# A change to a kernel

A Trainium2 kernel in Tile for eight cores. Each change is traced through the code before it is run; then its result is given, and at the end why.

## The inputs

From the reference program:

~~~python
kernel_name = 'mk_prb_d1_jaxref_r8_ab6775'
_drawn_inputs = setup_float32
def setup_float32(seed: int=0):
    np.random.seed(seed)
    _w = jnp.asarray
    def _L0_attn_setup():
        import jax, jax.numpy as jnp
        import numpy as np
        NUM_HEADS = 16
        PAD_ID = 0.0
        key = jax.random.key(0)
        ks = jax.random.split(key, 9)
        B, T, C = (2, 256, 128)
        x = jax.random.normal(ks[0], (B, T, C), dtype=jnp.float32)
        lim = (6.0 / (C + C)) ** 0.5
        def w(k):
            return jax.random.uniform(k, (C, C), dtype=jnp.float32, minval=-lim, maxval=lim)
        def b(k):
            return jax.random.uniform(k, (C,), dtype=jnp.float32)
        return {'x': x, 'wq_w': w(ks[1]), 'wq_b': b(ks[2]), 'wk_w': w(ks[3]), 'wk_b': b(ks[4]), 'wv_w': w(ks[5]), 'wv_b': b(ks[6]), 'wo_w': w(ks[7]), 'wo_b': b(ks[8])}
    _L0_attn_in = _L0_attn_setup()
    def _L0_ffn_setup():
        import jax, jax.numpy as jnp
        import numpy as np
        N_EXP = 8
        TOP_K = 2
        CAPACITY_FACTOR = 1.25
        key = jax.random.key(0)
        ks = jax.random.split(key, 5)
        B, T, D = (4, 128, 128)
        H = 4 * D
        E = N_EXP
        x = jax.random.normal(ks[0], (B, T, D), jnp.float32)
        gate_w = jax.random.normal(ks[1], (D, E), jnp.float32) * 0.02
        c_fc = jax.random.normal(ks[2], (E, D, H), jnp.float32) * 0.02
        fc_bias = jnp.zeros((E, 1, H), jnp.float32)
        c_proj = jax.random.normal(ks[3], (E, H, D), jnp.float32) * 0.02
        proj_bias = jnp.zeros((E, 1, D), jnp.float32)
        return dict(x=x, gate_w=gate_w, c_fc=c_fc, fc_bias=fc_bias, c_proj=c_proj, proj_bias=proj_bias)
    _L0_ffn_in = _L0_ffn_setup()
    _d = {'L0_attn_x': _L0_attn_in['x'], 'L0_attn_wq_w': _L0_attn_in['wq_w'], 'L0_attn_wq_b': _L0_attn_in['wq_b'], 'L0_attn_wk_w': _L0_attn_in['wk_w'], 'L0_attn_wk_b': _L0_attn_in['wk_b'], 'L0_attn_wv_w': _L0_attn_in['wv_w'], 'L0_attn_wv_b': _L0_attn_in['wv_b'], 'L0_attn_wo_w': _L0_attn_in['wo_w'], 'L0_attn_wo_b': _L0_attn_in['wo_b'], 'L0_ffn_gate_w': _L0_ffn_in['gate_w'], 'L0_ffn_c_fc': _L0_ffn_in['c_fc'], 'L0_ffn_fc_bias': _L0_ffn_in['fc_bias'], 'L0_ffn_c_proj': _L0_ffn_in['c_proj'], 'L0_ffn_proj_bias': _L0_ffn_in['proj_bias']}
    _x0 = _d['L0_attn_x']
    _d['L0_attn_x'] = jax.random.normal(jax.random.fold_in(jax.random.key(0), 1), (8, 512, 128), dtype=_x0.dtype)
    del _x0
    return _d
def setup_float32(seed=0):
    import zlib
    import numpy as np
    out = dict(_drawn_inputs(seed))
    spreads = {'L0_ffn_fc_bias': (0.0, 0.625), 'L0_ffn_proj_bias': (0.0, 0.1)}
    factors = {'L0_attn_wk_b': 8.0}
    for name, (base, spread) in spreads.items():
        noise = np.random.default_rng([zlib.crc32(name.encode()), seed]).standard_normal(out[name].shape)
        drawn = base * np.exp(spread * noise) if base else spread * noise
        out[name] = jnp.asarray(drawn.astype(out[name].dtype))
    for name, factor in factors.items():
        out[name] = (out[name] * factor).astype(out[name].dtype)
    return out
def setup_inputs():
    return {k: jnp.asarray(v).astype(jnp.bfloat16) for k, v in setup_float32(0).items()}
~~~

## The kernel

This version passes the check below.

~~~python
from contextlib import ExitStack
import numpy as np
import concourse.bass as bass
import concourse.tile as tile
from concourse import mybir
from concourse.libnrt import (
    PhysicalAddress,
    get_dma_mask_from_physical,
    logical_to_physical_core_id,
)
F32 = mybir.dt.float32
BF = mybir.dt.bfloat16
U32 = mybir.dt.uint32
F16 = mybir.dt.float16
ALU = mybir.AluOpType
ACTF = mybir.ActivationFunctionType
AX = mybir.AxisListType
ET = mybir.EngineType
GROUPS = [list(range(8))]
ALL = ("core_a", "core_b", "hbm")
C0 = 192
HC = C0 // 2
NS = 8 * C0
def input_shard_spec():
    return {"L0_attn_x": (ALL, None, None)}
def b3(ap, shape, pat, **kw):
    return ap.rearrange(pat, **kw).to_broadcast(shape)
def kernel(tc, ins, outs):
    nc = tc.nc
    x = ins["L0_attn_x"]
    out = outs[0]
    CAP = 1280.0
    SCALE = 8 ** -0.5
    V_ = nc.vector
    G_ = nc.gpsimd
    A_ = nc.scalar
    T_ = nc.tensor
    lt = np.zeros((8, 8), np.float32)
    for p in range(8):
        lt[p, :p] = 1.0
    lt_dram = nc.inline_tensor(lt, name="lt_tab")
    yd = nc.dram_tensor("yd", [NS, 128], BF)
    with (
        tc.sbuf_pool(name="const", bufs=1) as cp,
        tc.sbuf_pool(name="work", bufs=1) as wp,
        tc.sbuf_pool(name="pp", bufs=5) as pp,
        tc.psum_pool(name="psS", bufs=2) as psS,
        tc.psum_pool(name="psV", bufs=1) as psV,
        tc.psum_pool(name="psM", bufs=1) as psM,
        tc.psum_pool(name="psG", bufs=2) as psG,
        tc.manual_schedule(),
        ExitStack() as stack,
    ):
        Y = wp.tile([HC, 16, 128], BF, name="Y")
        Yg = wp.tile([128, 2, 4, 128], BF, name="Yg")
        xgT = wp.tile([128, NS], BF, name="xgT")
        fin = [wp.tile([128, 256], BF, name=f"fin{h}") for h in range(2)]
        acc = wp.tile([128, 4, 128], F32, name="acc")
        NG = 13
        units = [("x", n) for n in range(NG)] + [("g", e) for e in range(8)] + [("x", n) for n in range(NG, 32)]
        live = {}
        hs = {}
        pvs = {}
        def pre_unit(u):
            if u >= len(units):
                return
            kind, n = units[u]
            S = psS.tile([128, 4, 256], F32, name="S", tag="S")
            live[u] = [S, None]
            if kind == "x":
                j, g, kt = n // 8, n % 8 // 4, n % 4
                for i in range(2):
                    if j < 2:
                        q_ = QM[:, :, 128 * j:128 * (j + 1)]
                    else:
                        q_ = QM[:, :, 256:512].rearrange("c i (b p) -> c i b p", p=128)[:, :, :, 64 * (j - 2):64 * (j - 1)]
                    T_.matmul(S[:, 2 * i:2 * i + 2, :].rearrange("p a b -> p (a b)"),
                              lhsT=KM[2 * g + i][:, 128 * kt:128 * (kt + 1)], rhs=q_, start=True, stop=True)
            else:
                for t in range(4):
                    T_.matmul(S[:, t, 0:C0], lhsT=W1[:, n, t:512:4], rhs=xgT[:, C0 * n:C0 * (n + 1)],
                              start=True, stop=True)
        def act_unit(u):
            kind, n = units[u]
            S = live[u][0]
            if kind == "x":
                P = pp.tile([128, 8, 128], BF, name="P", tag="P")
                A_.activation(P[:].rearrange("p h q -> p (h q)"), S[:].rearrange("p a b -> p (a b)"), ACTF.Exp, scale=SCALE)
            else:
                P = pp.tile([128, 4, C0], BF, name="H", tag="H")
                A_.activation(P[:], S[:, :, 0:C0], ACTF.Gelu)
            live[u][1] = P
        def post_unit(u):
            kind, n = units[u]
            P = live.pop(u)[1]
            if kind == "x":
                j, g, kt = n // 8, n % 8 // 4, n % 4
                if n % 8 == 0:
                    pvs[j] = psV.tile([128, 16, 9], F32, name="pv", tag="pv")
                for i in range(8):
                    h = 8 * g + i
                    T_.matmul(pvs[j][:, h, :], lhsT=P[:, i, :], rhs=V[:, kt, h, :],
                              start=(n % 8 == 0 and i == 0), stop=(kt == 3), skip_group_check=True)
            else:
                hs[n] = P
        def y_half(q):
            n, hf = q // 2, q % 2
            if q % 4 == 0:
                pvs["y"] = psG.tile([HC, 4, 128], F32, name="y", tag="g")
            y = pvs["y"]
            for t in range(4):
                T_.matmul(y[:, q % 4, :], lhsT=hs[n][:, t, HC * hf:HC * (hf + 1)], rhs=W2[:, n, t, :],
                          start=(t == 0), stop=(t == 3))
            if q % 4 == 3:
                e2 = n // 2
                V_.tensor_tensor(Y[:, 4 * e2:4 * e2 + 4, :].rearrange("p (e f) d -> p e f d", f=2),
                                 y[:].rearrange("p (e f) d -> p e f d", f=2),
                                 b3(pb[:, 2 * e2:2 * e2 + 2, :], [HC, 2, 2, 128], "p e (o d) -> p e o d", o=1), op=ALU.add)
                nc.sync.dma_start(out=yd[4 * HC * e2:4 * HC * (e2 + 1), :].rearrange("(c p) d -> p c d", p=HC),
                                  in_=Y[:, 4 * e2:4 * e2 + 4, :])
        ot = {}
        def fin1(j, half=2):
            pv = pvs[j]
            if half != 1:
                ot[j] = wp.tile([128, 16, 8], BF, name=f"o{j}")
            sl = [slice(0, 8), slice(8, 16), slice(0, 16)][half]
            n = sl.stop - sl.start
            rec = wp.tile([128, 16], F32, name=f"rec{j}{half}")
            V_.reciprocal(rec[:, sl], pv[:, sl, 8])
            V_.tensor_tensor(ot[j][:, sl, :], pv[:, sl, 0:8], b3(rec[:, sl], [128, n, 8], "p (h o) -> p h o", o=1), op=ALU.mult)
        def fin2(j):
            pso = psM.tile([128, 128], BF, name="pso", tag="m")
            T_.transpose(pso[:], ot[j][:].rearrange("p h d -> p (h d)"), ident[:])
            oT = wp.tile([128, 128], BF, name=f"oT{j}")
            V_.tensor_scalar(oT[:], pso[:], colsT[:, 1:2], None, op0=ALU.add)
            ot[j] = oT
        def fin3(j):
            psa = psM.tile([128, 256], F32, name="psa", tag="m")
            if j < 2:
                T_.matmul(psa[:, 0:128], lhsT=ot[j][:], rhs=WT[:, 3, :], start=True, stop=True)
                V_.tensor_tensor(acc[:, j, :], acc[:, j, :], psa[:, 0:128], op=ALU.add)
            else:
                sl = slice(64 * (j - 2), 64 * (j - 1))
                for b in range(2):
                    T_.matmul(psa[sl, 128 * b:128 * (b + 1)], lhsT=ot[j][:, 64 * b:64 * (b + 1)], rhs=WT[:, 3, :],
                              start=True, stop=True)
                V_.tensor_tensor(fin[1][sl, :], acc[sl, 2:4, :].rearrange("p j d -> p (j d)"), psa[sl, :], op=ALU.add)
        eps = cp.tile([128, 1], F32, name="eps")
        V_.memset(eps[:], 1e-5)
        ones = cp.tile([128, 128], BF, name="ones")
        V_.memset(ones[:], 1.0)
        eps4 = cp.tile([128, 4], F32, name="eps4")
        V_.memset(eps4[:], 1e-5)
        mhalf = cp.tile([128, 4], F32, name="mhalf")
        V_.memset(mhalf[:], -0.5)
        scr = cp.tile([128, 1], F32, name="scr")
        A_.activation(scr[:], eps[:], ACTF.Exp)
        KM = [wp.tile([128, 512], BF, name=f"KM{r}") for r in range(4)]
        QM = wp.tile([128, 4, 512], BF, name="QM")
        V_.memset(KM[0][:], 0.0)
        V_.memset(KM[1][:], 0.0)
        outbuf = [cp.tile([128, 8, 256], BF, name=f"outbuf{h}") for h in range(2)]
        V_.memset(outbuf[0][:], 0.0)
        ones1 = cp.tile([1, 128], F32, name="ones1")
        V_.memset(ones1[:], 1.0)
        ident = cp.tile([128, 128], BF, name="ident")
        G_.memset(ident[:], 0.0)
        G_.affine_select(out=ident[:], in_=ident[:], compare_op=ALU.not_equal, fill=1.0, base=0,
                         pattern=[[-1, 128]], channel_multiplier=1)
        hm = cp.tile([128, 16], F32, name="hm")
        G_.memset(hm[:], 1.0)
        G_.affine_select(out=hm[:], in_=hm[:], compare_op=ALU.is_ge, fill=0.0, base=0,
                         pattern=[[-8, 16]], channel_multiplier=1)
        G_.affine_select(out=hm[:], in_=hm[:], compare_op=ALU.is_ge, fill=0.0, base=7,
                         pattern=[[8, 16]], channel_multiplier=-1)
        hm4 = cp.tile([128, 4], F32, name="hm4")
        V_.tensor_reduce(hm4[:], hm[:].rearrange("p (r i) -> p i r", i=4), axis=AX.X, op=ALU.add)
        hx = cp.tile([128, 4, 128], BF, name="hx")
        G_.tensor_copy(hx[:], b3(hm4[:], [128, 4, 128], "p (h o) -> p h o", o=1))
        X = cp.tile([128, 4, 128], BF, name="X")
        nc.sync.dma_start(out=X[:], in_=x[:, :, :].rearrange("a (p j) c -> p (a j) c", j=4))
        W4 = [cp.tile([128, 128], BF, name=f"W4{i}") for i in range(4)]
        colb = cp.tile([128, 2], BF, name="colb")
        gw = cp.tile([128, 8], BF, name="gw")
        nc.sync.dma_start(out=W4[0][:], in_=ins["L0_attn_wq_w"][:, :])
        nc.sync.dma_start(out=W4[1][:], in_=ins["L0_attn_wk_w"][:, :])
        nc.sync.dma_start(out=colb[:, 0:1], in_=ins["L0_attn_wq_b"][:].rearrange("(c o) -> c o", o=1))
        nc.sync.dma_start(out=W4[2][:], in_=ins["L0_attn_wv_w"][:, :])
        nc.sync.dma_start(out=gw[:], in_=ins["L0_ffn_gate_w"][:, :])
        nc.sync.dma_start(out=W4[3][:], in_=ins["L0_attn_wo_w"][:, :])
        nc.sync.dma_start(out=colb[:, 1:2], in_=ins["L0_attn_wv_b"][:].rearrange("(c o) -> c o", o=1))
        W1 = cp.tile([128, 8, 512], BF, name="W1")
        W1b = cp.tile([128, 8, 512], BF, name="W1b")
        nc.sync.dma_start(out=W1[127:128, :, :], in_=ins["L0_ffn_fc_bias"][:, :, :].rearrange("e o h -> o e h"))
        for h in range(2):
            sl = slice(4 * h, 4 * h + 4)
            nc.sync.dma_start(out=W1[0:127, sl, :], in_=ins["L0_ffn_c_fc"][sl, 0:127, :].rearrange("e d h -> d e h"))
            nc.sync.dma_start(out=W1b[0:127, sl, :],
                              in_=ins["L0_ffn_c_fc"][sl, 127:128, :].rearrange("e o h -> o e h").broadcast_to([127, 4, 512]))
        px = psS.tile([128, 2, 512], F32, name="px", tag="S")
        pst = psV.tile([128, 4, 128], BF, name="pst", tag="pv")
        pK = psG.tile([128, 512], F32, name="pK", tag="g")
        psw = psG.tile([128, 4, 128], BF, name="psw", tag="g")
        pA = psM.tile([128, 128], F32, name="pA", tag="m")
        st = wp.tile([128, 4, 6], F32, name="st")
        mv = wp.tile([128, 4, 2], F32, name="mv")
        rstd = wp.tile([128, 4], F32, name="rstd")
        ve = wp.tile([128, 4], F32, name="ve")
        xn = wp.tile([128, 4, 128], BF, name="xn")
        xT = wp.tile([128, 512], BF, name="xT")
        xnT = wp.tile([128, 512], BF, name="xnT")
        qT = wp.tile([128, 512], BF, name="qT")
        colsT = cp.tile([128, 2], F32, name="colsT")
        WT = cp.tile([128, 4, 128], BF, name="WT")
        S48 = [128, 4, 8]
        S248 = [128, 2, 4, 8]
        pre = wp.tile(S248, F32, name="pre")
        psg = px[:, 1, 0:40].rearrange("p (j e) -> p j e", e=8)
        def rpow(a, b):
            G_.tensor_tensor(ve[:, a:b], mv[:, a:b, 1], eps4[:, a:b], op=ALU.add)
            G_.tensor_tensor(rstd[:, a:b], ve[:, a:b], mhalf[:, a:b], op=ALU.pow)
        def warmup(n, o=pK):
            for _ in range(n):
                T_.matmul(o[:, 0:128], lhsT=ones[:], rhs=ones[:], start=True, stop=True)
        def qmask(i, a, b):
            V_.tensor_scalar(QM[:, i, a:b], qT[:, a:b], hm4[:, i:i + 1], None, op0=ALU.mult)
        def kmask(r):
            G_.tensor_copy(KM[r][32 * r:32 * r + 32, :], kb[32 * r:32 * r + 32, :])
        def norm(j, eng=V_):
            eng.tensor_scalar(xn[:, j, :], X[:, j, :], mv[:, j, 0:1], rstd[:, j:j + 1],
                              op0=ALU.subtract, op1=ALU.mult)
            if j < 3:
                T_.transpose(pst[:, j, :], xn[:, j, :], ident[:])
        warmup(17)
        for j in range(4):
            T_.matmul(px[:, 0, 128 * j:128 * (j + 1)], lhsT=X[:, j, :], rhs=ident[:], start=True, stop=True)
        for i in range(2):
            T_.transpose(psw[:, i, :], W4[i][:], ident[:])
        warmup(8)
        V_.bn_stats(st[:, 0, :], X[:, 0, :])
        V_.bn_aggr(mv[:, 0, :], st[:, 0, :])
        rpow(0, 1)
        A_.copy(WT[:, 0:2, :], psw[:, 0:2, :])
        for j in range(1, 4):
            V_.bn_stats(st[:, j, :], X[:, j, :])
        for j in range(1, 4):
            V_.bn_aggr(mv[:, j, :], st[:, j, :])
        rpow(1, 4)
        norm(0)
        T_.transpose(psw[:, 2, :], W4[2][:], ident[:])
        warmup(2)
        A_.copy(xT[:], px[:, 0, :])
        V_.tensor_copy(colsT[:, 0:1], colb[:, 0:1])
        V_.tensor_copy(xnT[:, 0:128], pst[:, 0, :])
        T_.matmul(pK[:, 0:128], lhsT=WT[:, 1, :], rhs=xnT[:, 0:128], start=True, stop=True)
        T_.matmul(pA[:], lhsT=WT[:, 0, :], rhs=xnT[:, 0:128], start=True, stop=True)
        for j in range(4):
            T_.matmul(psg[:, j, :], lhsT=xT[:, 128 * j:128 * (j + 1)], rhs=gw[:], start=True, stop=True)
        T_.matmul(psg[:, 4, :], lhsT=ones[:], rhs=gw[:], start=True, stop=True)
        for r in range(2):
            A_.copy(KM[r][32 * r:32 * r + 32, 0:128], pK[32 * r:32 * r + 32, 0:128])
        A_.copy(WT[:, 2, :], psw[:, 2, :])
        V_.memset(pre[:, :, 0, :], 0.0)
        norm(1)
        V_.tensor_scalar(qT[:, 0:128], pA[:], colsT[:, 0:1], None, op0=ALU.add)
        norm(2)
        norm(3, G_)
        T_.transpose(pst[:, 3, :], xn[:, 3, :], ident[:])
        V_.tensor_tensor(QM[:, :, 0:128], b3(qT[:, 0:128], [128, 4, 128], "p (o q) -> p o q", o=1), hx[:], op=ALU.mult)
        pre_unit(0)
        lg = wp.tile(S48, F32, name="lg")
        V_.tensor_copy(lg[:], psg[:, 4:5, :].to_broadcast(S48))
        V_.tensor_copy(xnT[:, 128:512], pst[:, 1:4, :].rearrange("p a b -> p (a b)"))
        T_.matmul(pK[:, 128:512], lhsT=WT[:, 1, :], rhs=xnT[:, 128:512], start=True, stop=True)
        km = wp.tile([128, 4], F32, name="km")
        V = wp.tile([128, 4, 16, 9], BF, name="V")
        V_.tensor_tensor(km[:], X[:, :, 0], mv[:, :, 0], op=ALU.not_equal)
        V_.tensor_tensor(lg[:], lg[:], mv[:, :, 0:1].to_broadcast(S48), op=ALU.mult)
        V_.tensor_tensor(lg[:], psg[:, 0:4, :], lg[:], op=ALU.subtract)
        for r in range(2):
            V_.tensor_copy(KM[r][32 * r:32 * r + 32, 128:256], pK[32 * r:32 * r + 32, 128:256])
        warmup(8, pA)
        pre_unit(1)
        T_.transpose(psw[:, 3, :], W4[3][:], ident[:])
        kb = wp.tile([128, 512], BF, name="kb")
        V_.tensor_copy(kb[:], pK[:])
        for r in range(2):
            V_.tensor_copy(KM[r][32 * r:32 * r + 32, 256:512], kb[32 * r:32 * r + 32, 256:512])
        V_.tensor_copy(WT[:, 3, :], psw[:, 3, :])
        V_.tensor_copy(V[:, :, :, 8], b3(km[:], [128, 4, 16], "p (j o) -> p j o", o=1))
        psv = psG.tile([128, 4, 128], F32, name="psv", tag="g")
        for j in range(4):
            T_.matmul(psv[:, j, :], lhsT=xnT[:, 128 * j:128 * (j + 1)], rhs=WT[:, 2, :], start=True, stop=True)
        def vcols():
            V_.tensor_scalar(V[:, 0, :, 0:8], psv[:, 0, :].rearrange("p (h d) -> p h d", d=8),
                             km[:, 0:1], None, op0=ALU.mult)
            V_.tensor_tensor(V[:, 1:4, :, 0:8], psv[:, 1:4, :].rearrange("p j (h d) -> p j h d", d=8),
                             b3(km[:, 1:4], [128, 3, 16, 8], "p (j h d) -> p j h d", h=1, d=1), op=ALU.mult)
        def route_q():
            psq = psM.tile([128, 384], F32, name="psq", tag="m")
            T_.matmul(psq[:], lhsT=WT[:, 0, :], rhs=xnT[:, 128:512], start=True, stop=True)
            V_.tensor_scalar(qT[:, 128:512], psq[:], colsT[:, 0:1], None, op0=ALU.add)
        upper = cp.tile([128, 128], BF, name="upper")
        G_.affine_select(out=upper[:], in_=ones[:], compare_op=ALU.is_gt, fill=0.0, base=0,
                         pattern=[[1, 128]], channel_multiplier=-1)
        iota8 = cp.tile([128, 8], F32, name="iota8")
        G_.iota(iota8[:], pattern=[[1, 8]], base=0, channel_multiplier=0, allow_small_or_imprecise_dtypes=True)
        rowno = cp.tile([128, C0], F16, name="rowno")
        G_.iota(rowno[:], pattern=[[1, C0]], base=1, channel_multiplier=0, allow_small_or_imprecise_dtypes=True)
        bo = cp.tile([128, 128], BF, name="bo")
        nc.sync.dma_start(out=bo[:], in_=ins["L0_attn_wo_b"][:].rearrange("(o c) -> o c", o=1).broadcast_to([128, 128]))
        W2 = cp.tile([128, 8, 4, 128], BF, name="W2")
        nc.sync.dma_start(out=W2[:], in_=ins["L0_ffn_c_proj"][:, :, :].rearrange("e (p t) d -> p e t d", t=4))
        pb = cp.tile([HC, 8, 128], BF, name="pb")
        nc.sync.dma_start(out=pb[:], in_=ins["L0_ffn_proj_bias"][:, :, :].rearrange("e o d -> o e d").broadcast_to([HC, 8, 128]))
        pid = nc.sync.partition_id()
        ltm = cp.tile([128, 8], F32, name="ltm")
        nc.sync.dma_start(out=ltm[:], in_=lt_dram[bass.ds(pid, 1), :].broadcast_to([128, 8]))
        m8 = wp.tile([128, 4, 8], F32, name="m8")
        i8 = wp.tile([128, 4, 8], U32, name="i8")
        i8f = wp.tile([128, 2, 4], F32, name="i8f")
        oh = wp.tile(S248, F32, name="oh")
        tot = wp.tile([128, 2, 8], BF, name="tot")
        lower = wp.tile([128, 2, 8], F32, name="lower")
        mine = wp.tile([1, 16], F32, name="mine")
        slot = wp.tile([128, 2, 4], F32, name="slot")
        vk = wp.tile([128, 2, 4], F32, name="vk")
        gidx = wp.tile([128, 2, 4], U32, name="gidx")
        xs = wp.tile([128, 4, 128], BF, name="xs")
        G = wp.tile([128, 4, NS], BF, name="G")
        ohs = wp.tile(S48, F32, name="ohs")
        rsel = wp.tile(S48, F32, name="rsel")
        every = wp.tile([1, 8, 16], F32, name="every")
        dl = wp.tile([128, 4], F32, name="dl")
        ed = wp.tile([128, 4], F32, name="ed")
        wk = wp.tile([128, 2, 4], F32, name="wk")
        wf = wp.tile([128, 2, 4], F32, name="wf")
        for r in (2, 3):
            G_.memset(KM[r][:], 0.0)
        def w1_bias(t):
            sl = slice(2 * t, 2 * t + 2)
            G_.tensor_tensor(W1[0:127, sl, :], W1[0:127, sl, :], W1b[0:127, sl, :], op=ALU.subtract)
        G_.tensor_copy(xs[:], xn[:])
        G_.memset(xs[:, :, 127:128], 1.0)
        kmask(2)
        kmask(3)
        w1_bias(0)
        w1_bias(1)
        G_.memset(outbuf[1][:], 0.0)
        w1_bias(2)
        w1_bias(3)
        def route_a():
            vcols()
            for j in range(4):
                V_.max(m8[:, j, :], lg[:, j, :])
            V_.tensor_tensor(dl[:], m8[:, :, 1], m8[:, :, 0], op=ALU.subtract)
            V_.tensor_tensor(dl[:], dl[:], rstd[:], op=ALU.mult)
            for j in range(4):
                V_.max_index(i8[:, j, :], m8[:, j, :], lg[:, j, :])
            V_.tensor_copy(i8f[:].rearrange("p k j -> p j k"), i8[:, :, 0:2])
            V_.tensor_tensor(oh[:], b3(iota8[:], S248, "p (a b e) -> p a b e", a=1, b=1),
                             b3(i8f[:], S248, "p k (j o) -> p k j o", o=1), op=ALU.is_equal)
            V_.tensor_copy(pre[:, :, 1, :], oh[:, :, 0, :])
            V_.tensor_tensor(pre[:, :, 2, :], oh[:, :, 0, :], oh[:, :, 1, :], op=ALU.add)
            V_.tensor_tensor(pre[:, :, 3, :], pre[:, :, 2, :], oh[:, :, 2, :], op=ALU.add)
            V_.tensor_tensor(tot[:], pre[:, :, 3, :], oh[:, :, 3, :], op=ALU.add)
        def route_b():
            psc = psM.tile([128, 2, 16], F32, name="psc", tag="m")
            T_.matmul(psc[:, 0, :], lhsT=upper[:], rhs=tot[:].rearrange("p k e -> p (k e)"), start=True, stop=True)
            T_.matmul(psc[:, 1, :], lhsT=ones[:], rhs=tot[:].rearrange("p k e -> p (k e)"), start=True, stop=True)
            V_.tensor_copy(lower[:], psc[:, 0, :].rearrange("p (k e) -> p k e", k=2))
            V_.tensor_copy(mine[:], psc[0:1, 1, :])
            V_.tensor_tensor(pre[:], pre[:], b3(lower[:], S248, "p k (o e) -> p k o e", o=1), op=ALU.add)
            qmask(0, 128, 256)
            a48 = wp.tile(S48, F32, name="a48")
            V_.tensor_tensor(a48[:], pre[:, 0], pre[:, 1], op=ALU.add)
            V_.tensor_tensor(ohs[:], oh[:, 0], oh[:, 1], op=ALU.add)
            qmask(1, 128, 256)
            V_.scalar_tensor_tensor(rsel[:], a48[:], 1.0, ohs[:], op0=ALU.add, op1=ALU.mult)
            qmask(2, 128, 256)
            qmask(3, 128, 256)
        def route_c():
            tmp2 = wp.tile(S248, F32, name="tmp2")
            V_.tensor_tensor(tmp2[:], oh[:], b3(rsel[:], S248, "p (o j) e -> p o j e", o=1), op=ALU.mult)
            V_.tensor_reduce(vk[:], tmp2[:], axis=AX.X, op=ALU.add)
            V_.scalar_tensor_tensor(slot[:], i8f[:], float(C0), vk[:], op0=ALU.mult, op1=ALU.add)
            V_.tensor_scalar(vk[:], vk[:], float(C0), None, op0=ALU.is_le)
            V_.scalar_tensor_tensor(gidx[:], slot[:], 1.0, vk[:], op0=ALU.subtract, op1=ALU.mult)
        def hot(t, js=range(4)):
            for j in js:
                for e in (2 * t, 2 * t + 1):
                    V_.tensor_scalar(G[:, j, C0 * e:C0 * (e + 1)], rowno[:], rsel[:, j, e:e + 1], None, op0=ALU.is_equal)
        def moe_in(t, js):
            n = 2 * C0
            for j in js:
                if j == 0:
                    pvs["xg"] = psG.tile([128, n], F32, name=f"psxg{t}", tag="g")
                T_.matmul(pvs["xg"][:], lhsT=xs[:, j, :], rhs=G[:, j, n * t:n * (t + 1)], start=(j == 0), stop=(j == 3))
                if j == 3:
                    V_.tensor_copy(xgT[:, n * t:n * (t + 1)], pvs["xg"][:])
        def exchange(cc):
            inc = cc.remote_dma_broadcast_einops(every[:], mine[:], remote_sem=cc.sems[3], repeat="R p f -> S p R f")
            cc.wait_inc(cc.sems[3], inc, acquire=[every[:]])
            G_.tensor_tensor(acc[:], X[:], b3(bo[:], [128, 4, 128], "p (o c) -> p o c", o=1), op=ALU.add)
        def weights_a():
            A_.activation(ed[:], dl[:], ACTF.Exp)
        def weights_b():
            V_.tensor_scalar(wk[:, 1, :], ed[:], 1.0, None, op0=ALU.add)
            V_.reciprocal(wk[:, 0, :], wk[:, 1, :])
            V_.tensor_tensor(wk[:, 1, :], wk[:, 0, :], ed[:], op=ALU.mult)
            pse = psM.tile([128, 8, 16], F32, name="pse", tag="m")
            T_.matmul(pse[:].rearrange("p r e -> p (r e)"), lhsT=ones1[:], rhs=every[:].rearrange("p r e -> p (r e)"),
                      start=True, stop=True)
            cnt = wp.tile([128, 8, 16], F32, name="cnt")
            V_.tensor_tensor(cnt[:], pse[:], b3(ltm[:], [128, 8, 16], "p (r o) -> p r o", o=1), op=ALU.mult)
            base = wp.tile([128, 2, 8], F32, name="base")
            V_.tensor_reduce(base[:].rearrange("p k e -> p (k e)"), cnt[:].rearrange("p r e -> p e r"), axis=AX.X, op=ALU.add)
            tot1 = wp.tile([128, 8], F32, name="tot1")
            V_.tensor_reduce(tot1[:], pse[:, :, 0:8].rearrange("p r e -> p e r"), axis=AX.X, op=ALU.add)
            V_.tensor_tensor(base[:, 1, :], base[:, 1, :], tot1[:], op=ALU.add)
            V_.tensor_tensor(pre[:], pre[:], b3(base[:], S248, "p k (o e) -> p k o e", o=1), op=ALU.add)
            keep = wp.tile(S248, F32, name="keep")
            V_.tensor_scalar(keep[:], pre[:], CAP, None, op0=ALU.is_lt)
            V_.tensor_tensor(keep[:], keep[:], oh[:], op=ALU.mult)
            V_.tensor_reduce(wf[:], keep[:], axis=AX.X, op=ALU.add)
            V_.tensor_tensor(wf[:], wf[:], wk[:], op=ALU.mult)
            V_.tensor_tensor(wf[:], wf[:], vk[:], op=ALU.mult)
        def gather():
            for j in range(4):
                for k in range(2):
                    G_.indirect_dma_start(Yg[:, k, j, :], None, yd[:, :],
                                          bass.IndirectOffsetOnAxis(gidx[:, k, j:j + 1], 0))
        def combine(j, last):
            V_.scalar_tensor_tensor(acc[:, j, :], Yg[:, 0, j, :], wf[:, 0, j:j + 1], acc[:, j, :], op0=ALU.mult, op1=ALU.add)
            o_ = fin[j // 2][:, 128 * (j % 2):128 * (j % 2 + 1)] if last else acc[:, j, :]
            V_.scalar_tensor_tensor(o_, Yg[:, 1, j, :], wf[:, 1, j:j + 1], acc[:, j, :], op0=ALU.mult, op1=ALU.add)
        def ship(h):
            b = min(h, 1)
            sl = [slice(0, 128), slice(0, 64), slice(64, 128)][h]
            for arm in tc.SwitchCoreId([ET.Pool], n=256):
                r = arm.logical % 8
                src = logical_to_physical_core_id(arm.logical, arm.node_id_4, trn_type="TRN2")
                dst = logical_to_physical_core_id(arm.logical - r, arm.node_id_4, trn_type="TRN2")
                pa = PhysicalAddress.from_phys(dst)
                cc.remote_dma(outbuf[b][sl, r, :], fin[b][sl, :], remote_sem=cc.sems[h], pid=pa.pnc,
                              routing_id=arm.pa.rid, dma_engine_mask=get_dma_mask_from_physical(src, dst))
                if r == 0:
                    n = 0
                    for rr in range(8):
                        s2 = logical_to_physical_core_id(arm.logical + rr, arm.node_id_4, trn_type="TRN2")
                        n += bin(get_dma_mask_from_physical(s2, dst)).count("1")
                    cc.wait_inc(cc.sems[h], n, acquire=[outbuf[b][sl, :, :]])
            ov = out[:, :, :].rearrange("r (p q) c -> p r (q c)", p=128)
            nc.sync.dma_start(out=ov[sl, :, 256 * b:256 * (b + 1)], in_=outbuf[b][sl, :, :])
        route_a()
        cc = stack.enter_context(tc.collective(replica_groups=GROUPS, sems=4,
                                               shared_outs=[every[:], outbuf[0][:], outbuf[1][:]]))
        xu = {n: u for u, (k, n) in enumerate(units) if k == "x"}
        gu = {n: u for u, (k, n) in enumerate(units) if k == "g"}
        hooks = {}
        def at(u, f, *a):
            hooks.setdefault(u, []).append((f, a))
        at(1, route_q)
        at(3, route_b)
        at(4, lambda: V_.tensor_copy(colsT[:, 1:2], colb[:, 1:2]))
        at(4, exchange, cc)
        at(5, hot, 0)
        at(6, hot, 1, (0, 1))
        at(7, fin1, 0)
        at(7, moe_in, 0, (0,))
        at(8, hot, 1, (2, 3))
        at(8, moe_in, 0, (1,))
        at(9, moe_in, 0, (2, 3))
        at(9, hot, 2)
        at(10, moe_in, 1, (0, 1))
        at(11, moe_in, 1, (2, 3))
        at(11, hot, 3, (0, 1))
        at(12, moe_in, 2, range(4))
        at(12, hot, 3, (2, 3))
        at(14, moe_in, 3, (0, 1))
        at(15, moe_in, 3, (2, 3))
        at(15, lambda: [qmask(i, 256, 512) for i in range(4)])
        at(13, fin2, 0)
        at(14, fin3, 0)
        at(6, weights_a)
        at(gu[2], route_c)
        at(xu[15], fin1, 1)
        at(xu[15] + 2, fin2, 1)
        at(xu[15] + 3, fin3, 1)
        at(xu[23], fin1, 2)
        at(xu[23] + 2, fin2, 2)
        at(xu[15] + 4, weights_b)
        last = len(units) - 1
        at(last - 5, combine, 0, True)
        at(last - 4, combine, 1, True)
        at(last - 4, ship, 0)
        at(last - 3, fin1, 3, 0)
        at(last - 3, combine, 2, False)
        at(last - 2, combine, 3, False)
        at(last - 2, fin3, 2)
        at(last - 1, ship, 1)
        q = 0
        for u, n in enumerate((0, 0, 1, 1, 2, 2, 2, 4, 2, 1, 1)):
            for _ in range(n):
                at(gu[0] + u, y_half, q)
                q += 1
        at(gu[7] + 3, gather)
        for u in range(len(units)):
            act_unit(u)
            pre_unit(u + 2)
            post_unit(u)
            for f, a_ in hooks.get(u, []):
                f(*a_)
        fin1(3, 1)
        fin2(3)
        fin3(3)
        ship(2)
~~~

## The check

Each version is built for the chip and then run in the instruction-level simulator with its race detector on. The run must end, and the outputs must be finite and agree with the reference within bounds. A version can fail by a data race, a semaphore race, a deadlock, NaN or inf, wrong values, a read of memory that it has not written, or a refusal by the build. The simulator fills memory that was never written with NaN and refuses most reads of bytes that still belong to an earlier tile. Tile gives a tile its slot at its first write; tiles of one tag take their slots in the order in which the code first writes them, while other ready work may be reordered; a deadlock over slots is found when the kernel is built. The race detector takes semaphore waits and drains, with what follows from them, as order. Queue order serves between TensorE's matmuls and transposes, except in the row-tile case below; on another engine it does not order a compute instruction's write after an earlier compute instruction's read, whatever the distance. It also counts as data races, when nothing orders them, two engines on one PSUM bank and 32-partition quadrant, reads included; two matmuls from different row tiles of one tiling mode into one bank and quadrant; and two Pool instructions in which different Q7 cores both read or both write the same 16 partitions, the cores being counted from each operand's start partition. A wait on an engine's compute instruction covers its earlier compute instructions. Most reads of SBUF or PSUM bytes last written under another tensor's name are refused, padding included.

## Change 1, to the kernel above

~~~diff
--- before.py
+++ after.py
@@ -31,6 +31,7 @@
     out = outs[0]
     CAP = 1280.0
     SCALE = 8 ** -0.5
+    LIM = (80.0 / SCALE) ** 2 / 128
     V_ = nc.vector
     G_ = nc.gpsimd
     A_ = nc.scalar
@@ -85,7 +86,8 @@
             S = live[u][0]
             if kind == "x":
                 P = pp.tile([128, 8, 128], BF, name="P", tag="P")
-                A_.activation(P[:].rearrange("p h q -> p (h q)"), S[:].rearrange("p a b -> p (a b)"), ACTF.Exp, scale=SCALE)
+                A_.activation(P[:].rearrange("p h q -> p (h q)"), S[:].rearrange("p a b -> p (a b)"), ACTF.Exp,
+                              scale=(sc0 if n < 8 else sc1)[:])
             else:
                 P = pp.tile([128, 4, C0], BF, name="H", tag="H")
                 A_.activation(P[:], S[:, :, 0:C0], ACTF.Gelu)
@@ -115,7 +117,7 @@
                 e2 = n // 2
                 V_.tensor_tensor(Y[:, 4 * e2:4 * e2 + 4, :].rearrange("p (e f) d -> p e f d", f=2),
                                  y[:].rearrange("p (e f) d -> p e f d", f=2),
-                                 b3(pb[:, 2 * e2:2 * e2 + 2, :], [HC, 2, 2, 128], "p e (o d) -> p e o d", o=1), op=ALU.add)
+                                 b3(pb[0:HC, 2 * e2:2 * e2 + 2, :], [HC, 2, 2, 128], "p e (o d) -> p e o d", o=1), op=ALU.add)
                 nc.sync.dma_start(out=yd[4 * HC * e2:4 * HC * (e2 + 1), :].rearrange("(c p) d -> p c d", p=HC),
                                   in_=Y[:, 4 * e2:4 * e2 + 4, :])
         ot = {}
@@ -144,7 +146,8 @@
                 for b in range(2):
                     T_.matmul(psa[sl, 128 * b:128 * (b + 1)], lhsT=ot[j][:, 64 * b:64 * (b + 1)], rhs=WT[:, 3, :],
                               start=True, stop=True)
-                V_.tensor_tensor(fin[1][sl, :], acc[sl, 2:4, :].rearrange("p j d -> p (j d)"), psa[sl, :], op=ALU.add)
+                V_.scalar_tensor_tensor(fin[1][sl, :], psa[sl, :], good[sl, :], acc[sl, 2:4, :].rearrange("p j d -> p (j d)"),
+                                        op0=ALU.mult, op1=ALU.add)
         eps = cp.tile([128, 1], F32, name="eps")
         V_.memset(eps[:], 1e-5)
         ones = cp.tile([128, 128], BF, name="ones")
@@ -161,8 +164,10 @@
         V_.memset(KM[1][:], 0.0)
         outbuf = [cp.tile([128, 8, 256], BF, name=f"outbuf{h}") for h in range(2)]
         V_.memset(outbuf[0][:], 0.0)
-        ones1 = cp.tile([1, 128], F32, name="ones1")
-        V_.memset(ones1[:], 1.0)
+        onesf = cp.tile([128, 128], F32, name="onesf")
+        V_.memset(onesf[:], 1.0)
+        good = cp.tile([128, 1], F32, name="good")
+        V_.memset(good[:], 1.0)
         ident = cp.tile([128, 128], BF, name="ident")
         G_.memset(ident[:], 0.0)
         G_.affine_select(out=ident[:], in_=ident[:], compare_op=ALU.not_equal, fill=1.0, base=0,
@@ -215,6 +220,13 @@
         S48 = [128, 4, 8]
         S248 = [128, 2, 4, 8]
         pre = wp.tile(S248, F32, name="pre")
+        rsum = wp.tile([128, 16], F32, name="rsum")
+        hmR = wp.tile([128, 16], BF, name="hmR")
+        sq = wp.tile([128, 512], BF, name="sq")
+        junk = wp.tile([128, 64], F32, name="junk")
+        viol = wp.tile([128, 2], F32, name="viol")
+        sc0 = wp.tile([128, 1], F32, name="sc0")
+        sc1 = wp.tile([128, 1], F32, name="sc1")
         psg = px[:, 1, 0:40].rearrange("p (j e) -> p j e", e=8)
         def rpow(a, b):
             G_.tensor_tensor(ve[:, a:b], mv[:, a:b, 1], eps4[:, a:b], op=ALU.add)
@@ -246,28 +258,36 @@
         for j in range(1, 4):
             V_.bn_aggr(mv[:, j, :], st[:, j, :])
         rpow(1, 4)
+        T_.matmul(px[:, 1, 128:256], lhsT=WT[:, 1, :], rhs=WT[:, 1, :], start=True, stop=True)
         norm(0)
         T_.transpose(psw[:, 2, :], W4[2][:], ident[:])
         warmup(2)
-        A_.copy(xT[:], px[:, 0, :])
         V_.tensor_copy(colsT[:, 0:1], colb[:, 0:1])
+        V_.tensor_reduce(rsum[:], px[:, 1, 128:256].rearrange("p (h d) -> p h d", d=8), axis=AX.X, op=ALU.add,
+                         apply_absolute_value=True)
         V_.tensor_copy(xnT[:, 0:128], pst[:, 0, :])
         T_.matmul(pK[:, 0:128], lhsT=WT[:, 1, :], rhs=xnT[:, 0:128], start=True, stop=True)
         T_.matmul(pA[:], lhsT=WT[:, 0, :], rhs=xnT[:, 0:128], start=True, stop=True)
+        A_.copy(xT[:], px[:, 0, :])
         for j in range(4):
             T_.matmul(psg[:, j, :], lhsT=xT[:, 128 * j:128 * (j + 1)], rhs=gw[:], start=True, stop=True)
         T_.matmul(psg[:, 4, :], lhsT=ones[:], rhs=gw[:], start=True, stop=True)
         for r in range(2):
             A_.copy(KM[r][32 * r:32 * r + 32, 0:128], pK[32 * r:32 * r + 32, 0:128])
         A_.copy(WT[:, 2, :], psw[:, 2, :])
+        A_.activation(sq[:, 0:128], qT[:, 0:128], ACTF.Square)
         V_.memset(pre[:, :, 0, :], 0.0)
+        V_.tensor_tensor(hmR[:], rsum[:], hm[:], op=ALU.mult)
         norm(1)
         V_.tensor_scalar(qT[:, 0:128], pA[:], colsT[:, 0:1], None, op0=ALU.add)
         norm(2)
         norm(3, G_)
         T_.transpose(pst[:, 3, :], xn[:, 3, :], ident[:])
         V_.tensor_tensor(QM[:, :, 0:128], b3(qT[:, 0:128], [128, 4, 128], "p (o q) -> p o q", o=1), hx[:], op=ALU.mult)
+        T_.matmul(px[:, 1, 64:80], lhsT=sq[:, 0:128], rhs=hmR[:], start=True, stop=True)
+        V_.tensor_scalar(junk[:, 0:16], px[:, 1, 64:80], LIM, 0.0, op0=ALU.is_gt, op1=ALU.add, accum_out=viol[:, 0:1])
         pre_unit(0)
+        T_.matmul(px[:, 1, 80:81], lhsT=onesf[:], rhs=viol[:, 0:1], start=True, stop=True)
         lg = wp.tile(S48, F32, name="lg")
         V_.tensor_copy(lg[:], psg[:, 4:5, :].to_broadcast(S48))
         V_.tensor_copy(xnT[:, 128:512], pst[:, 1:4, :].rearrange("p a b -> p (a b)"))
@@ -275,6 +295,7 @@
         km = wp.tile([128, 4], F32, name="km")
         V = wp.tile([128, 4, 16, 9], BF, name="V")
         V_.tensor_tensor(km[:], X[:, :, 0], mv[:, :, 0], op=ALU.not_equal)
+        V_.tensor_scalar(sc0[:], px[:, 1, 80:81], 0.5, SCALE, op0=ALU.is_lt, op1=ALU.mult)
         V_.tensor_tensor(lg[:], lg[:], mv[:, :, 0:1].to_broadcast(S48), op=ALU.mult)
         V_.tensor_tensor(lg[:], psg[:, 0:4, :], lg[:], op=ALU.subtract)
         for r in range(2):
@@ -311,8 +332,8 @@
         nc.sync.dma_start(out=bo[:], in_=ins["L0_attn_wo_b"][:].rearrange("(o c) -> o c", o=1).broadcast_to([128, 128]))
         W2 = cp.tile([128, 8, 4, 128], BF, name="W2")
         nc.sync.dma_start(out=W2[:], in_=ins["L0_ffn_c_proj"][:, :, :].rearrange("e (p t) d -> p e t d", t=4))
-        pb = cp.tile([HC, 8, 128], BF, name="pb")
-        nc.sync.dma_start(out=pb[:], in_=ins["L0_ffn_proj_bias"][:, :, :].rearrange("e o d -> o e d").broadcast_to([HC, 8, 128]))
+        pb = cp.tile([128, 8, 128], BF, name="pb")
+        nc.sync.dma_start(out=pb[:], in_=ins["L0_ffn_proj_bias"][:, :, :].rearrange("e o d -> o e d").broadcast_to([128, 8, 128]))
         pid = nc.sync.partition_id()
         ltm = cp.tile([128, 8], F32, name="ltm")
         nc.sync.dma_start(out=ltm[:], in_=lt_dram[bass.ds(pid, 1), :].broadcast_to([128, 8]))
@@ -322,7 +343,8 @@
         oh = wp.tile(S248, F32, name="oh")
         tot = wp.tile([128, 2, 8], BF, name="tot")
         lower = wp.tile([128, 2, 8], F32, name="lower")
-        mine = wp.tile([1, 16], F32, name="mine")
+        mine = wp.tile([1, 18], F32, name="mine")
+        V_.memset(mine[:, 17:18], 0.0)
         slot = wp.tile([128, 2, 4], F32, name="slot")
         vk = wp.tile([128, 2, 4], F32, name="vk")
         gidx = wp.tile([128, 2, 4], U32, name="gidx")
@@ -330,7 +352,11 @@
         G = wp.tile([128, 4, NS], BF, name="G")
         ohs = wp.tile(S48, F32, name="ohs")
         rsel = wp.tile(S48, F32, name="rsel")
-        every = wp.tile([1, 8, 16], F32, name="every")
+        keep = wp.tile(S248, F32, name="keep")
+        over = wp.tile([1, 8, 9], F32, name="over")
+        nbad = wp.tile([1, 1], F32, name="nbad")
+        bad = wp.tile([1, 1], U32, name="bad")
+        every = wp.tile([1, 8, 18], F32, name="every")
         dl = wp.tile([128, 4], F32, name="dl")
         ed = wp.tile([128, 4], F32, name="ed")
         wk = wp.tile([128, 2, 4], F32, name="wk")
@@ -369,7 +395,7 @@
             T_.matmul(psc[:, 0, :], lhsT=upper[:], rhs=tot[:].rearrange("p k e -> p (k e)"), start=True, stop=True)
             T_.matmul(psc[:, 1, :], lhsT=ones[:], rhs=tot[:].rearrange("p k e -> p (k e)"), start=True, stop=True)
             V_.tensor_copy(lower[:], psc[:, 0, :].rearrange("p (k e) -> p k e", k=2))
-            V_.tensor_copy(mine[:], psc[0:1, 1, :])
+            V_.tensor_copy(mine[:].rearrange("p (k e) -> p k e", k=2)[:, :, 0:8], psc[0:1, 1, :].rearrange("p (k e) -> p k e", k=2))
             V_.tensor_tensor(pre[:], pre[:], b3(lower[:], S248, "p k (o e) -> p k o e", o=1), op=ALU.add)
             qmask(0, 128, 256)
             a48 = wp.tile(S48, F32, name="a48")
@@ -378,7 +404,17 @@
             qmask(1, 128, 256)
             V_.scalar_tensor_tensor(rsel[:], a48[:], 1.0, ohs[:], op0=ALU.add, op1=ALU.mult)
             qmask(2, 128, 256)
+            V_.tensor_tensor(sq[:, 128:512], qT[:, 128:512], qT[:, 128:512], op=ALU.mult)
             qmask(3, 128, 256)
+            pz = psM.tile([128, 64], F32, name="pz", tag="m")
+            for j in range(3):
+                T_.matmul(pz[:, 16 * j:16 * (j + 1)], lhsT=sq[:, 128 * (j + 1):128 * (j + 2)], rhs=hmR[:], start=True, stop=True)
+            V_.tensor_copy(colsT[:, 1:2], colb[:, 1:2])
+            V_.tensor_scalar(junk[:, 16:64], pz[:, 0:48], LIM, viol[:, 0:1], op0=ALU.is_gt, op1=ALU.add, accum_out=viol[:, 1:2])
+            T_.matmul(pz[:, 48:49], lhsT=onesf[:], rhs=viol[:, 1:2], start=True, stop=True)
+            hot(0, (0,))
+            V_.tensor_scalar(sc1[:], pz[:, 48:49], 0.5, SCALE, op0=ALU.is_lt, op1=ALU.mult)
+            V_.tensor_scalar(mine[:, 8:9], pz[0:1, 48:49], 1000.0, None, op0=ALU.mult)
         def route_c():
             tmp2 = wp.tile(S248, F32, name="tmp2")
             V_.tensor_tensor(tmp2[:], oh[:], b3(rsel[:], S248, "p (o j) e -> p o j e", o=1), op=ALU.mult)
@@ -408,23 +444,97 @@
             V_.tensor_scalar(wk[:, 1, :], ed[:], 1.0, None, op0=ALU.add)
             V_.reciprocal(wk[:, 0, :], wk[:, 1, :])
             V_.tensor_tensor(wk[:, 1, :], wk[:, 0, :], ed[:], op=ALU.mult)
-            pse = psM.tile([128, 8, 16], F32, name="pse", tag="m")
-            T_.matmul(pse[:].rearrange("p r e -> p (r e)"), lhsT=ones1[:], rhs=every[:].rearrange("p r e -> p (r e)"),
+            pse = psM.tile([128, 8, 18], F32, name="pse", tag="m")
+            T_.matmul(pse[:].rearrange("p r e -> p (r e)"), lhsT=onesf[0:1, :], rhs=every[:].rearrange("p r e -> p (r e)"),
                       start=True, stop=True)
-            cnt = wp.tile([128, 8, 16], F32, name="cnt")
-            V_.tensor_tensor(cnt[:], pse[:], b3(ltm[:], [128, 8, 16], "p (r o) -> p r o", o=1), op=ALU.mult)
-            base = wp.tile([128, 2, 8], F32, name="base")
-            V_.tensor_reduce(base[:].rearrange("p k e -> p (k e)"), cnt[:].rearrange("p r e -> p e r"), axis=AX.X, op=ALU.add)
+            cnt = wp.tile([128, 8, 18], F32, name="cnt")
+            V_.tensor_tensor(cnt[:], pse[:], b3(ltm[:], [128, 8, 18], "p (r o) -> p r o", o=1), op=ALU.mult)
+            base9 = wp.tile([128, 2, 9], F32, name="base")
+            base = base9[:, :, 0:8]
+            V_.tensor_reduce(base9[:].rearrange("p k e -> p (k e)"), cnt[:].rearrange("p r e -> p e r"), axis=AX.X, op=ALU.add)
             tot1 = wp.tile([128, 8], F32, name="tot1")
             V_.tensor_reduce(tot1[:], pse[:, :, 0:8].rearrange("p r e -> p e r"), axis=AX.X, op=ALU.add)
-            V_.tensor_tensor(base[:, 1, :], base[:, 1, :], tot1[:], op=ALU.add)
-            V_.tensor_tensor(pre[:], pre[:], b3(base[:], S248, "p k (o e) -> p k o e", o=1), op=ALU.add)
-            keep = wp.tile(S248, F32, name="keep")
+            V_.tensor_tensor(base9[:, 1, 0:8], base9[:, 1, 0:8], tot1[:], op=ALU.add)
+            V_.tensor_tensor(pre[:], pre[:], b3(base, S248, "p k (o e) -> p k o e", o=1), op=ALU.add)
             V_.tensor_scalar(keep[:], pre[:], CAP, None, op0=ALU.is_lt)
             V_.tensor_tensor(keep[:], keep[:], oh[:], op=ALU.mult)
             V_.tensor_reduce(wf[:], keep[:], axis=AX.X, op=ALU.add)
             V_.tensor_tensor(wf[:], wf[:], wk[:], op=ALU.mult)
             V_.tensor_tensor(wf[:], wf[:], vk[:], op=ALU.mult)
+        def check():
+            V_.tensor_tensor(over[:], every[:, :, 0:9], every[:, :, 9:18], op=ALU.add)
+            V_.tensor_scalar(over[:], over[:], C0 + 0.5, 0.0, op0=ALU.is_gt, op1=ALU.add, accum_out=nbad[:])
+            V_.tensor_scalar(bad[:], nbad[:], 0.5, None, op0=ALU.is_gt)
+        def fallback():
+            flag = nc.values_load(bad[0:1, 0:1], min_val=0, max_val=1)
+            with tc.If(flag == 1):
+                wt = wp.tile(S48, F32, name="wt")
+                for k in range(2):
+                    V_.tensor_tensor(keep[:, k], keep[:, k], b3(wk[:, k, :], S48, "p (j o) -> p j o", o=1), op=ALU.mult)
+                V_.tensor_tensor(wt[:], keep[:, 0], keep[:, 1], op=ALU.add)
+                V_.memset(wf[:], 0.0)
+                V_.memset(good[:], 0.0)
+                V_.tensor_tensor(acc[:], X[:], b3(bo[:], [128, 4, 128], "p (o c) -> p o c", o=1), op=ALU.add)
+                pen = wp.tile([128, 4], F32, name="pen")
+                V_.tensor_scalar(pen[:], km[:], 1.0, 1e30, op0=ALU.subtract, op1=ALU.mult)
+                D = wp.tile([128, 4, 128], BF, name="D")
+                for j in range(4):
+                    V_.tensor_scalar(D[:, j, :], ident[:], pen[:, j:j + 1], None, op0=ALU.mult)
+                pT = psG.tile([128, 4, 128], BF, name="pT", tag="g")
+                for j in range(4):
+                    T_.transpose(pT[:, j, :], xs[:, j, :], ident[:])
+                xsT = wp.tile([128, 512], BF, name="xsT")
+                V_.tensor_copy(xsT[:], pT[:].rearrange("p j t -> p (j t)"))
+                with tc.For_i(0, 4, 1) as j:
+                    o = wp.tile([128, 16, 8], BF, name="os")
+                    for h in range(16):
+                        r, i = h // 4, h % 4
+                        S = psS.tile([128, 4, 256], F32, name="S", tag="S")
+                        s_ = S[:, 0:2, :].rearrange("p a b -> p (a b)")
+                        T_.matmul(s_, lhsT=QM[:, i, bass.ds(j * 128, 128)], rhs=KM[r][:], start=True, stop=False)
+                        T_.matmul(s_, lhsT=ones[:], rhs=D[:].rearrange("p j t -> p (j t)"), start=False, stop=True)
+                        m = wp.tile([128, 2], F32, name="ms")
+                        den = wp.tile([128, 1], F32, name="dens")
+                        V_.tensor_reduce(m[:, 0:1], s_, axis=AX.X, op=ALU.max)
+                        V_.tensor_scalar(m[:, 1:2], m[:, 0:1], -SCALE, None, op0=ALU.mult)
+                        P = wp.tile([128, 512], BF, name="Ps")
+                        A_.activation(P[:], s_, ACTF.Exp, bias=m[:, 1:2], scale=SCALE, accum_out=den[:])
+                        pP = psG.tile([128, 4, 128], BF, name="pP", tag="g")
+                        for kt in range(4):
+                            T_.transpose(pP[:, kt, :], P[:, 128 * kt:128 * (kt + 1)], ident[:])
+                        PT = wp.tile([128, 4, 128], BF, name="PTs")
+                        V_.tensor_copy(PT[:], pP[:])
+                        po = psM.tile([128, 8], F32, name="po", tag="m")
+                        for kt in range(4):
+                            T_.matmul(po[:], lhsT=PT[:, kt, :], rhs=V[:, kt, h, 0:8], start=(kt == 0), stop=(kt == 3))
+                        V_.reciprocal(den[:], den[:])
+                        V_.tensor_scalar(o[:, h, :], po[:], den[:], None, op0=ALU.mult)
+                    pso = psM.tile([128, 128], BF, name="pso", tag="m")
+                    T_.transpose(pso[:], o[:].rearrange("p h d -> p (h d)"), ident[:])
+                    oT = wp.tile([128, 128], BF, name="oTs")
+                    V_.tensor_scalar(oT[:], pso[:], colsT[:, 1:2], None, op0=ALU.add)
+                    psa = psM.tile([128, 128], F32, name="psa", tag="m")
+                    T_.matmul(psa[:], lhsT=oT[:], rhs=WT[:, 3, :], start=True, stop=True)
+                    aj = acc[:, bass.ds(j, 1), :].rearrange("p o d -> p (o d)")
+                    V_.tensor_tensor(aj, aj, psa[:], op=ALU.add)
+                with tc.For_i(0, 8, 1) as e:
+                    H = wp.tile([128, 4, 512], BF, name="Hs")
+                    for t2 in range(2):
+                        S = psS.tile([128, 4, 256], F32, name="S", tag="S")
+                        for t in range(2):
+                            T_.matmul(S[:, 2 * t:2 * t + 2, :].rearrange("p a b -> p (a b)"),
+                                      lhsT=W1[:, bass.ds(e, 1), 2 * t2 + t:512:4].rearrange("p o h -> p (o h)"), rhs=xsT[:],
+                                      start=True, stop=True)
+                        A_.activation(H[:, 2 * t2:2 * t2 + 2, :].rearrange("p a b -> p (a b)"),
+                                      S[:].rearrange("p a b -> p (a b)"), ACTF.Gelu)
+                    for j in range(4):
+                        py = psG.tile([128, 128], F32, name="py", tag="g")
+                        for t in range(4):
+                            T_.matmul(py[:], lhsT=H[:, t, 128 * j:128 * (j + 1)],
+                                      rhs=W2[:, bass.ds(e, 1), t, :].rearrange("p o d -> p (o d)"), start=(t == 0), stop=(t == 3))
+                        yt = wp.tile([128, 128], F32, name="yt")
+                        V_.tensor_tensor(yt[:], py[:], pb[:, bass.ds(e, 1), :].rearrange("p o d -> p (o d)"), op=ALU.add)
+                        V_.scalar_tensor_tensor(acc[:, j, :], yt[:], wt[:, j, bass.ds(e, 1)], acc[:, j, :], op0=ALU.mult, op1=ALU.add)
         def gather():
             for j in range(4):
                 for k in range(2):
@@ -462,9 +572,8 @@
             hooks.setdefault(u, []).append((f, a))
         at(1, route_q)
         at(3, route_b)
-        at(4, lambda: V_.tensor_copy(colsT[:, 1:2], colb[:, 1:2]))
         at(4, exchange, cc)
-        at(5, hot, 0)
+        at(5, hot, 0, (1, 2, 3))
         at(6, hot, 1, (0, 1))
         at(7, fin1, 0)
         at(7, moe_in, 0, (0,))
@@ -490,6 +599,8 @@
         at(xu[23], fin1, 2)
         at(xu[23] + 2, fin2, 2)
         at(xu[15] + 4, weights_b)
+        at(xu[15] + 4, check)
+        at(xu[15] + 6, fallback)
         last = len(units) - 1
         at(last - 5, combine, 0, True)
         at(last - 4, combine, 1, True)
~~~

### Trace

1. Hunks in order.
 - `LIM` is added: (80/SCALE)²/128, about 400.
 - `act_unit`: the Exp scale becomes `sc0` or `sc1`, [128,1] F32.
 - `y_half` reads `pb[0:HC]`. `fin3` uses `good` for j ≥ 2.
 - `ones1` becomes `onesf` [128,128]. `good` is set to 1.
 - Seven small tiles: `rsum`, `hmR`, `sq`, `junk`, `viol`, `sc0`, `sc1`.
 - Prologue: a Gram matmul into `px[:, 1, 128:256]`, `rsum`, the `xT` copy moved down, a Square of `qT` into `sq`, `hmR`, a matmul into `px[:, 1, 64:80]`, `viol`, a matmul into `px[:, 1, 80:81]`, then `sc0`.
 - `pb` has 128 rows. `mine` and `every` have width 18. `over`, `nbad`, `bad` are new.
 - `route_b`: `sq[:, 128:512]`, `pz` (tag m), the `colsT[:, 1:2]` copy, `sc1`, `mine[:, 8:9]`, and `hot(0, (0,))` moved in.
 - `weights_b` uses a stride of 18. `check` and `fallback` are new, hooked at `xu[15] + 4` and `xu[15] + 6`.

2. `LIM` and the zero region. `px` bank 1 holds psg in columns 0:40, the bounds in 64:81 and the Gram product in 128:256. All groups there are single matmuls with start and stop both true. The Trainium skill says the first matmul's flag clears the bank's bits and not its data, so completed columns keep their values. None of these groups accumulates later. This closes.

3. Gram operands. `T_.matmul(px[:, 1, 128:256], lhsT=WT[:, 1, :], rhs=WT[:, 1, :]...)` follows `A_.copy(WT[:, 0:2, :], psw[:, 0:2, :])`, so WT[:,1] is written. The `rsum` reduction views 128 columns as 16×8 and gives [128,16], which matches. `hmR` = `rsum` × `hm`, both [128,16], and `hm` is written by Pool earlier. This closes.

4. The moved `A_.copy(xT[:], px[:, 0, :])` still precedes the psg matmuls that read `xT`. The K and Q matmuls placed before it read only WT and xnT. This closes.

5. Who writes `qT[:, 0:128]` before the Square? The lines run in this order:
 `A_.copy(WT[:, 2, :], psw[:, 2, :])`
 `A_.activation(sq[:, 0:128], qT[:, 0:128], ACTF.Square)`
 `V_.memset(pre[:, :, 0, :], 0.0)`
 `V_.tensor_tensor(hmR[:], rsum[:], hm[:], op=ALU.mult)`
 `norm(1)`
 `V_.tensor_scalar(qT[:, 0:128], pA[:], colsT[:, 0:1], None, op0=ALU.add)`
 The last one is the first write of `qT` anywhere. Above the Square, `qT` appears only in `qT = wp.tile([128, 512], BF, name="qT")` and inside `qmask`, which is defined but not yet called. The other writer, `route_q`, runs at hook 1 and covers columns 128:512.

6. Could dependency tracking turn that around? Dependencies come from the order in which accesses are traced. With the read first, the pair is a write after a read: the `tensor_scalar` is made to wait for the Square, and nothing makes the Square wait for it. A reorder that put the write first would break that edge. `qT` is in a bufs=1 pool under its own name, and its slot is given at its first write, so at the Square it has no written bytes at all. This is a read of memory never written, on every schedule.

7. What would follow from it? `sq[:, 0:128]` would be NaN, and `lhsT=sq[:, 0:128]` would carry it into `px[:, 1, 64:80]`. The `is_gt` against `LIM` might hide a NaN as 0, so an output NaN is not certain. The read itself comes first.

8. `viol` and `sc0`. `viol[:, 0:1]` comes from the accumulator, the `onesf` matmul sums it over partitions with fp32 on both sides, and `sc0` reads column 80. `pre_unit(0)` takes the second S slot. `pre_unit(1)` needs px's slot; the last px readers, the `lg` subtraction and `sc0`, are both coded above it. This closes.

9. `mine`: columns 0:8 and 9:17 come from the split copy, 8 from `pz`, 17 from the memset. All 18 are written before `exchange` at hook 4. `every` is [1,8,18] and receives 18 per rank. `base9` has 18 columns per partition, and `base9[:, 1, 0:8]` is columns 9:17, the k=1 counts. `pse` takes 144 × 4 = 576 bytes, within a bank. This closes.

10. `route_b`: `pz` follows `psc` in tag m (bufs=1), whose readers `lower` and `mine` are above it. `qT[:, 128:512]` was written by `route_q` at hook 1. `sc1` is first read at n = 8, after hook 3. `hot(0, (0,))` follows `rsel`. The remaining `hot` at hook 5 takes j = 1, 2, 3. This closes.

11. `fallback` and the S slots. Units 0–12 are x, 13–20 are g, and x15 is u=23, so the hook is u=29. `pre_unit(31)` has already run there, so `live` holds units 30 and 31, both slots of `psS` (bufs=2). Inside the `If`, `S = psS.tile([128, 4, 256], F32, name="S", tag="S")` wants a slot, while `act_unit(30)`, which frees one, is coded after the block. Can the activation be placed ahead of the block? It is ready and outside the `If`; other ready work may be reordered, but `manual_schedule` may keep the coded order, and the printed lines do not settle which. A slot deadlock is therefore a real possibility. Tag g is clear: y quarters total 16 and end at u=23. Tag m's `pse` is read out at 27.

12. `check`: `over` is [1,8,9]; column 8 is 1000 × violations + 0. `bad` is U32 and is written before `values_load`. `keep` and `wk` are written in `weights_b` at hook 27. `good` is memset at the start. These close.

13. Weighing. The Square of `qT` ahead of its only writer is certain on every schedule and sits in the prologue. The S slot cycle at u=29 depends on how work around the `If` is placed. If the builder holds the coded order it could report that cycle before any run, yet the unwritten tile is met earlier in the code by both tracing and simulation. The forecast is a refused read of never-written `qT` bytes.

Verdict before the run: it reads memory that it has not written, or goes out of bounds (chance of passing: 3 in 100).

### Result

The version deadlocked.

~~~text
concourse.bass_interp.DeadlockException: Deadlock detected!
Tile S_1027 (needed by I-992, BassTileConditionalBlock from kernel.py::470) is waiting for a slot of tag 'S' (without tag= or offset=, a tile's tag is its name) of pool 'psS' (bufs=2); all of that tag's slots are held by S_954, S_967.
If the tiles on a line above must be live at the same time, raise bufs= for their tag or give some of them another tag.
Core 0, ins I-1456, InstActivation from kernel.py::89 deadlocked waiting for instruction I-992, BassTileConditionalBlock from kernel.py::470 to start in instruction I-1456
Core 0, ins I-1458, InstMatmult from kernel.py::78 deadlocked waiting for instruction I-1373, InstMatmult from kernel.py::494 to start in instruction I-1458
Core 0, ins I-1458, InstMatmult from kernel.py::78 deadlocked waiting for instruction I-992, BassTileConditionalBlock from kernel.py::470 to start in instruction I-1458
Core 0, ins I-1458, InstMatmult from kernel.py::78 deadlocked waiting for instruction I-1420, InstMatmult from kernel.py::525 to start in instruction I-1458
Core 0, ins I-1459, InstMatmult from kernel.py::78 deadlocked waiting for instruction I-1373, InstMatmult from kernel.py::494 to start in instruction I-1459
Core 0, ins I-1459, InstMatmult from kernel.py::78 deadlocked waiting for instruction I-1458, InstMatmult from kernel.py::78 to start in instruction I-1459
Core 0, ins I-1459, InstMatmult from kernel.py::78 deadlocked waiting for instruction I-1420, InstMatmult from kernel.py::525 to start in instruction I-1459
Core 0, ins I-1460, InstMatmult from kernel.py::104 deadlocked waiting for instruction I-1456, InstActivation from kernel.py::89 to complete in instruction I-1460
Core 0, ins I-1460, InstMatmult from kernel.py::104 deadlocked waiting for instruction I-1459, InstMatmult from kernel.py::78 to start in instruction I-1460
Core 0, ins I-1461, InstMatmult from kernel.py::104 deadlocked waiting for instruction I-1456, InstActiva
~~~

## Trying a fix

Step 11 found this: `S_954` and `S_967` are units 30 and 31, `S_1027` belongs to `fallback` in block I-992, and I-1456 is `act_unit(30)`. The block needs PSUM outside `psS`; tag g is idle and adds no bank. Step 5's early Square is mended too.

~~~diff
--- before.py
+++ after.py
@@ -276,9 +276,9 @@
             A_.copy(KM[r][32 * r:32 * r + 32, 0:128], pK[32 * r:32 * r + 32, 0:128])
         A_.copy(WT[:, 2, :], psw[:, 2, :])
-        A_.activation(sq[:, 0:128], qT[:, 0:128], ACTF.Square)
         V_.memset(pre[:, :, 0, :], 0.0)
         V_.tensor_tensor(hmR[:], rsum[:], hm[:], op=ALU.mult)
         norm(1)
         V_.tensor_scalar(qT[:, 0:128], pA[:], colsT[:, 0:1], None, op0=ALU.add)
+        A_.activation(sq[:, 0:128], qT[:, 0:128], ACTF.Square)
         norm(2)
         norm(3, G_)
@@ -490,6 +490,6 @@
                     for h in range(16):
                         r, i = h // 4, h % 4
-                        S = psS.tile([128, 4, 256], F32, name="S", tag="S")
-                        s_ = S[:, 0:2, :].rearrange("p a b -> p (a b)")
+                        S = psG.tile([128, 512], F32, name="Sa", tag="g")
+                        s_ = S[:]
                         T_.matmul(s_, lhsT=QM[:, i, bass.ds(j * 128, 128)], rhs=KM[r][:], start=True, stop=False)
                         T_.matmul(s_, lhsT=ones[:], rhs=D[:].rearrange("p j t -> p (j t)"), start=False, stop=True)
@@ -520,12 +520,9 @@
                 with tc.For_i(0, 8, 1) as e:
                     H = wp.tile([128, 4, 512], BF, name="Hs")
-                    for t2 in range(2):
-                        S = psS.tile([128, 4, 256], F32, name="S", tag="S")
-                        for t in range(2):
-                            T_.matmul(S[:, 2 * t:2 * t + 2, :].rearrange("p a b -> p (a b)"),
-                                      lhsT=W1[:, bass.ds(e, 1), 2 * t2 + t:512:4].rearrange("p o h -> p (o h)"), rhs=xsT[:],
-                                      start=True, stop=True)
-                        A_.activation(H[:, 2 * t2:2 * t2 + 2, :].rearrange("p a b -> p (a b)"),
-                                      S[:].rearrange("p a b -> p (a b)"), ACTF.Gelu)
+                    for t in range(4):
+                        S = psG.tile([128, 512], F32, name="Sh", tag="g")
+                        T_.matmul(S[:], lhsT=W1[:, bass.ds(e, 1), t:512:4].rearrange("p o h -> p (o h)"), rhs=xsT[:],
+                                  start=True, stop=True)
+                        A_.activation(H[:, t, :], S[:], ACTF.Gelu)
                     for j in range(4):
                         py = psG.tile([128, 128], F32, name="py", tag="g")
~~~

The block no longer asks for a slot of tag S, so units 30 and 31 may stay live across it. Each replacement fills one 2 KiB bank of tag g, whose last y tile is read at u=23; its two slots turn over through the reads. The Square now follows the write of `qT`. The remaining risk is a fault the build stop hid, in the dynamic loops, the `If` or the flag load. Chance of passing: 77 in 100.

The patched version passed the check.

The run confirms that the build now finds its slots and that the outputs agree; the patched version was not run on a chip. It does not show that the `If` body executed, and it tested neither hunk group alone. The patch cures the fault. It gives up the two-bank Gelu, now four calls per expert, and shares tag g's two slots with `pP` and `py`.

## Why change 1 failed

A conditional block is scheduled as one unit, so it can start only when the tiles first written inside it can have slots, and no later instruction can run within it to free one. This comes from the message and the stated rule on slots and first writes. The message's line on I-1456 closes the cycle: the activation that would free unit 30's slot waits for the block to start. Before the change no hook asked for a tile of `psS`: in the unit loop its slots turned over through `act_unit` and `pre_unit` alone.

The second rule is step 6's: a read traced before a tile's only write gets no edge to that write. No run tested it alone.

On a chip. The build stops while the instructions are being ordered, so no program exists and nothing reaches a chip.

The trace in hindsight. Step 11 found the exact cycle, then left it open: "`manual_schedule` may keep the coded order, and the printed lines do not settle which". Step 13 ranked it below the `qT` read. The printed code pointed the other way: `tc.manual_schedule()` stands in the pool list, and `pre_unit(u + 2)` keeps both slots held at every hook up to u=37. With the coded order kept, a block at u=29 could not find a slot.

Step 13 was also false in holding that the unwritten tile "is met earlier in the code by both tracing and simulation". Slots are assigned during the build, which reached the deadlock without reporting the read.

Steps 5 and 6 describe a second fault that the printed lines support. The failing version never reached simulation, so no message confirms it. The patched version does not have it, since the Square now follows the `tensor_scalar`.

To carry over. When a conditional block is hooked into a software-pipelined loop, count the slots of each tag that live units hold at that hook. If they hold all slots of a tag that the block requests, and the readers that free them are coded after it and kept there, the build deadlocks, and that comes before any fault that only a run can show.
